# A change to a kernel

A Trainium2 kernel in raw Bass. Each change is traced through the code before it is run; then its result is given, and at the end why.

## The inputs

From the reference program:

~~~python
kernel_name = 'mk_recurrent_d1_jaxref_r2_e43003'
_drawn_inputs = setup_inputs
def setup_inputs(seed: int=0):
    np.random.seed(seed)
    _w = jnp.asarray
    def _L0_attn_setup():
        import jax, jax.numpy as jnp
        import numpy as np
        B, C, L = (64, 256, 2048)
        key = jax.random.key(seed)
        x = jax.random.normal(key, (B, C, L), dtype=jnp.float32)
        return {'x': x}
    _L0_attn_in = _L0_attn_setup()
    def _L0_ffn_setup():
        import jax, jax.numpy as jnp
        import numpy as np
        def sparsemax(z):
            E = z.shape[-1]
            z_sorted = -jnp.sort(-z, axis=-1)
            z_cum = jnp.cumsum(z_sorted, axis=-1)
            k = jnp.arange(1, E + 1, dtype=z.dtype)
            support = 1.0 + k * z_sorted > z_cum
            k_z = jnp.sum(support, axis=-1, keepdims=True)
            tau_sum = jnp.take_along_axis(z_cum, k_z.astype(jnp.int32) - 1, axis=-1)
            tau = (tau_sum - 1.0) / k_z.astype(z.dtype)
            return jnp.maximum(z - tau, 0.0)
        key = jax.random.key(seed)
        ks = jax.random.split(key, 6)
        B, S, D_IN, D_OUT, E, R = (8, 1024, 2048, 2048, 8, 16)
        x = jax.random.normal(ks[0], (B, S, D_IN), dtype=jnp.float32)
        W_base = jax.random.normal(ks[1], (D_OUT, D_IN), dtype=jnp.float32) * D_IN ** (-0.5)
        b_base = jax.random.normal(ks[2], (D_OUT,), dtype=jnp.float32) * 0.01
        W_router = jax.random.normal(ks[3], (E, D_IN), dtype=jnp.float32) * D_IN ** (-0.5)
        b_router = jnp.zeros((E,), dtype=jnp.float32)
        lora_A = jax.random.normal(ks[4], (E, D_IN, R), dtype=jnp.float32) * D_IN ** (-0.5)
        lora_B = jnp.zeros((E, R, D_OUT), dtype=jnp.float32)
        return {'x': x, 'W_base': W_base, 'b_base': b_base, 'W_router': W_router, 'b_router': b_router, 'lora_A': lora_A, 'lora_B': lora_B}
    _L0_ffn_in = _L0_ffn_setup()
    _d = {'L0_attn_x': _L0_attn_in['x'], 'L0_ffn_W_base': _L0_ffn_in['W_base'], 'L0_ffn_b_base': _L0_ffn_in['b_base'], 'L0_ffn_W_router': _L0_ffn_in['W_router'], 'L0_ffn_b_router': _L0_ffn_in['b_router'], 'L0_ffn_lora_A': _L0_ffn_in['lora_A'], 'L0_ffn_lora_B': _L0_ffn_in['lora_B']}
    _x0 = _d['L0_attn_x']
    _d['L0_attn_x'] = jax.random.normal(jax.random.fold_in(jax.random.key(seed), 1), (2, 2048, 2048), dtype=_x0.dtype)
    del _x0
    return _d
def setup_inputs(seed=0):
    import zlib
    import numpy as np
    out = dict(_drawn_inputs(seed))
    spreads = {'L0_ffn_b_router': (0.0, 0.658), 'L0_ffn_lora_B': (0.0, 0.1)}
    factors = {'L0_ffn_b_base': 8.0}
    for name, (base, spread) in spreads.items():
        noise = np.random.default_rng([zlib.crc32(name.encode()), seed]).standard_normal(out[name].shape)
        drawn = base * np.exp(spread * noise) if base else spread * noise
        out[name] = jnp.asarray(drawn.astype(out[name].dtype))
    for name, factor in factors.items():
        out[name] = (out[name] * factor).astype(out[name].dtype)
    return out
~~~

## The kernel

This version passes the check below. Parts that the changes do not touch are left out, as marked.

~~~python
def build(nc, x, W, b_base, Wr, b_router, lora_A, lora_B, out, g_dram):
    from contextlib import ExitStack
    import concourse.bass as bass
    from concourse import mybir
    F32, F16, BF16, U32 = mybir.dt.float32, mybir.dt.float16, mybir.dt.bfloat16, mybir.dt.uint32
    ALU = mybir.AluOpType
    ACT = mybir.ActivationFunctionType
    AX = mybir.AxisListType
    ds = bass.ds
    P = 128
    _, C, L = x.shape
    O = W.shape[0]
    E, _, R = lora_A.shape
    ER = E * R
    KB = L // P
    CH = 512
    NQ = L // CH
    BPQ = CH // P
    HALF = KB // 2
    PAIRS = C // P
    AUG = ER + E
    XS = 2.0 ** 8
    EPS = 1e-5
    AHEAD = 1
    EXP = 1 << 23
    B_PAIRS = 8
    B_STATS = PAIRS // B_PAIRS
    D_STEPS = B_PAIRS
    D_PAIRS = (PAIRS - B_PAIRS) // D_STEPS
    B_TILES = 2 * B_PAIRS
    WT = O // P
    IT_A, IT_R, IT_AT, IT_W = 0, 1, 2, 3
    ITEMS = IT_W + WT
    G_X0 = 0
    G_A = G_X0 + 4
    G_X1 = G_A + 4
    G_AT = G_X1 + 4
    G_W = G_AT + 4
    G_X2 = G_W + 4 * WT
    TB = G_X2 - 4 * 2
    HB = TB - 4
    PX = 8
    xr = x.rearrange("b c l -> (b c) l")
    outr = out.rearrange("b c l -> (b c) l")
    with ExitStack() as ctx:
        def sb(name, shape, dt):
            return ctx.enter_context(nc.sbuf_tensor(name, shape, dt))
        def sem(name):
            return ctx.enter_context(nc.semaphore(name))
        w_hi = sb("w_hi", [P, KB, O], F16)
        w_lo = sb("w_lo", [P, KB, O], F16)
        a_hi = sb("a_hi", [P, KB, AUG], F16)
        a_lo = sb("a_lo", [P, KB, AUG], F16)
        b_lora = sb("b_lora", [ER, O], F32)
        unscale = sb("unscale", [P, O], BF16)
        bias = sb("bias", [P, O], F32)
# ... lines 57 to 60 left out
        xc = sb("xc", [P, 2, CH], F32)
        zs = sb("zs", [P, 2, CH], F32)
        ident = sb("ident", [P, P], F32)
        mean = sb("mean", [P, 2, PAIRS + 1], F32)
        rs = sb("rs", [P, 2, PAIRS + 1], F32)
        rstd = sb("rstd", [P, 2, PAIRS + 1], F32)
        nmr = sb("nmr", [P, 2, PAIRS + 1], F32)
# ... lines 68 to 70 left out
        vare = sb("vare", [P, 2], F32)
        std = sb("std", [P, 2], F32)
        r2 = sb("r2", [P, 2], F32)
        l1 = sb("l1", [P, ITEMS], F32)
        eb = sb("eb", [P, ITEMS], U32)
        sc = sb("sc", [P, ITEMS], U32)
        us = sb("us", [P, ITEMS], U32)
# ... lines 78 to 92 left out
        sp_n = sb("sp_n", [P, 4], F32)
        work = sb("work", [P, 4 * L + 1024], F32)
        stage = [work[:, (2 + k) % 4 * L:((2 + k) % 4 + 1) * L] for k in range(4)]
        a_grouped = bias[:, :]
        diag = [work[:, 4 * L + k * CH:4 * L + (k + 1) * CH] for k in range(2)]
        acc = [work[:, n * L:(n + 1) * L] for n in range(2)]
        xp = [work[:, (2 + n) * L:(3 + n) * L] for n in range(2)]
# ... lines 100 to 106 left out
        zb = [ctx.enter_context(nc.psum_tensor(f"zb{k}", [P, CH], F32)) for k in range(4)]
        tp = [ctx.enter_context(nc.psum_tensor(f"tp{k}", [P, CH], F32)) for k in range(2)]
        hb = ctx.enter_context(nc.psum_tensor("hb", [P, CH], F32))
        hwb = ctx.enter_context(nc.psum_tensor("hwb", [P, CH], F32))
        s_const = sem("s_const")
        s_ident = sem("s_ident")
        s_x0 = sem("s_x0")
        s_item = [sem(f"s_item{k}") for k in range(4)]
        s_ag = sem("s_ag")
        s_l1 = sem("s_l1")
        s_scaled = sem("s_scaled")
        s_at = sem("s_at")
# ... lines 119 to 123 left out
        s_rowu = sem("s_rowu")
        s_var = sem("s_var")
        s_std = sem("s_std")
        s_rstd = sem("s_rstd")
        s_xc = [sem(f"s_xc{k}") for k in range(2)]
        s_xn = sem("s_xn")
        s_tp = sem("s_tp")
# ... lines 131 to 135 left out
        s_hwT = sem("s_hwT")
# ... lines 137 to 139 left out
        s_gst = [sem(f"s_gst{k}") for k in range(2)]
        s_xp = sem("s_xp")
        s_xnp = sem("s_xnp")
        s_acc = sem("s_acc")
# ... lines 144 to 150 left out
        TILES_D = 2 * D_PAIRS
# ... lines 152 to 161 left out
        UNITS = len(units)
# ... lines 163 to 167 left out
        def tile_of(i, t):
            return B_TILES + TILES_D * i + t, B_PAIRS + D_PAIRS * i + t // 2, t % 2
        def next_of(j, n):
            return (j, 1) if n == 0 else (j + 1, 0)
        def rows(n, j):
            return ds(j * P + n * C, P)
        def cols(q):
            return slice(q * CH, (q + 1) * CH)
        def unit_place(i, u):
# ... lines 177 to 181 left out
        block = ctx.enter_context(nc.Block())
        @block.sync
        def _(sp):
            raw0 = [bias[:, :], b_lora[:, :]]
            for n in range(2):
                sp.dma_start(raw0[n], xr[rows(n, 0), :]).then_inc(s_x0, 16)
            sp.dma_start(stage[IT_A].rearrange("p (e v) -> p e v", e=E),
                         lora_A.rearrange("e (p k) r -> p e (k r)", p=P)).then_inc(s_item[IT_A], 16)
            sp.dma_start(stage[IT_R][0:E, :], Wr).then_inc(s_item[IT_R], 16)
            def load_chunk(T, j, n, q, group=None):
                if group is not None:
                    sp.wait_ge(s_tp, group + 1)
                sp.dma_start(xc[:, q % 2, :], xr[rows(n, j), cols(q)]).then_inc(s_xc[q % 2], 16)
            def load_w(m):
                k = (IT_W + m) % 4
                sp.dma_start(stage[k], W[m * P:(m + 1) * P, :]).then_inc(s_item[k], 16)
            load_chunk(0, 0, 0, 0)
            load_chunk(0, 0, 0, 1)
            load_w(0)
            load_chunk(0, 0, 0, 2, G_X0)
            load_chunk(0, 0, 0, 3, G_X0 + 1)
            load_chunk(1, 0, 1, 0, G_X0 + 2)
            load_chunk(1, 0, 1, 1, G_X0 + 3)
            sp.wait_ge(s_ag, 1)
            load_w(1)
            sp.wait_ge(s_rt, 1)
            load_w(2)
            sp.wait_ge(s_var, 1)
            sp.dma_start(b_lora[:, :], lora_B.rearrange("e r o -> (e r) o")).then_inc(s_const, 16)
            sp.dma_start(bias_r[:, :], b_router.rearrange("(a e) -> a e", a=1).to_broadcast([P, E]))\
                .then_inc(s_const, 16)
            sp.wait_ge(s_tp, G_A + 4)
            sp.dma_start(bias[:, :], b_base.rearrange("(a o) -> a o", a=1).to_broadcast([P, O])).then_inc(s_const, 16)
            load_chunk(1, 0, 1, 2, G_X1)
            load_chunk(1, 0, 1, 3, G_X1 + 1)
            load_chunk(2, 1, 0, 0, G_X1 + 2)
            load_chunk(2, 1, 0, 1, G_X1 + 3)
            for m in range(3, WT):
                sp.wait_ge(s_tp, G_AT + 4 * (m - 2))
                load_w(m)
            def load_pair(p, order):
                if not isinstance(order, int) or order > 0:
                    sp.wait_ge(s_acc, AHEAD + order)
                for n in range(2):
                    sp.dma_start(xp[n], xr[rows(n, p), :]).then_inc(s_xp, 16)
            sp.wait_ge(s_tp, G_X2)
            load_pair(1, 0)
            load_chunk(2, 1, 0, 2, G_X2)
            load_chunk(2, 1, 0, 3, G_X2 + 1)
            load_pair(0, 1)
            with sp.Fori(1, B_PAIRS) as i:
                for n in range(2):
                    T = 2 * i + n
# ... lines 235 to 238 left out
            for k in range(2):
                sp.wait_ge(s_gst[k], AHEAD + 16 * B_TILES * 2)
            def load_unit(i, k, ahead=0):
                n, j, q, _ = unit_place(i, units[k])
                b = k % 2
                down = ahead * P
                sp.dma_start(xa[b], xr[down:, :][rows(n, j), cols(q)]).then_inc(s_fl[b], 16)
                sp.dma_start(xo[b], xr[down:, :][rows(1 - n, j), cols(q)]).then_inc(s_fl[b], 16)
                if units[k][0] == "early":
# ... lines 248 to 281 left out
        def _(pool):
            nc.gpsimd.memset(ident[:, :], 0.0).then_inc(s_ident, 1)
            nc.gpsimd.memset(ones[:, :], 1.0).then_inc(s_ident, 1)
            nc.gpsimd.memset(one8[:, :], 1.0).then_inc(s_ident, 1)
            for e in range(E):
                nc.gpsimd.memset(kio[:, e:e + 1], float(e + 1)).then_inc(s_ident, 1)
            for s in (s_hw, s_hwT, s_hwtp, s_z, s_acc, *s_gst, *s_out):
                nc.gpsimd.nop().then_inc(s, AHEAD)
            for tab in (mean, rs):
                nc.gpsimd.memset(tab[:, :, :], 0.0).then_inc(s_ident, 1)
            pool.wait_ge(s_ident, 5 + E)
            nc.gpsimd.affine_select(out=ident[:, :], in_=ident[:, :], compare_op=ALU.not_equal, fill=1.0,
                                    base=0, pattern=[[-1, P]], channel_multiplier=1).then_inc(s_ident, 1)
        IDENT = 6 + E
        def item_dst(w, a, m, q):
            if m >= IT_W:
                return w[:, 4 * q:4 * q + 4, (m - IT_W) * P:(m - IT_W + 1) * P]
            return a[:, 4 * q:4 * q + 4, 0:ER]
        def item_group(m):
            return G_AT if m == IT_AT else G_W + 4 * (m - IT_W)
        def x_group(T):
            return (G_X0, G_X1, G_X2)[T]
        @block.scalar
        def _(act):
            def row_sums(m):
                np_ = E if m == IT_R else P
                if m == IT_AT:
                    act.wait_ge(s_at, 1)
                else:
                    act.wait_ge(s_item[m % 4], 16 * (m // 4 + (m % 4 != IT_AT)))
                if m == IT_AT:
                    spare = a_lo[:, :, 0:ER]
                else:
                    at = (m - IT_W if m >= IT_W else WT - 1) * P
                    spare = w_lo[0:np_, :, at:at + P]
                nc.scalar.activation(spare, stage[m % 4][0:np_, :].rearrange("p (k c) -> p k c", k=KB), ACT.Abs,
                                     accum_out=l1[0:np_, m:m + 1]).then_inc(s_l1, 1)
            def root():
                nc.scalar.activation(std[:, :], vare[:, :], ACT.Sqrt).then_inc(s_std, 1)
            def evacuate(dst, bank, group):
                act.wait_ge(s_tp, group + 1)
                nc.scalar.activation(dst, tp[bank][:, :].rearrange("p (k r) -> p k r", k=4), ACT.Copy)\
                    .then_inc(s_hi, 1)
            def item_hi(m):
                for q in range(4):
                    evacuate(item_dst(w_hi, a_hi, m, q), q % 2, item_group(m) + q)
            def hi_part(n, q, group):
                evacuate(xt_hi[:, n, 4 * q:4 * q + 4, :], q % 2, group)
            def hwT_out(T, n):
                act.wait_ge(s_hwtp, AHEAD + T + 1)
                nc.scalar.activation(hwT[:, n, :], hwb[0:ER, 0:P], ACT.Copy).then_inc(s_hwT, 1)
            def silu(count, b):
                act.wait_ge(s_zb, count + 1)
                nc.scalar.activation(zs[:, b, :], zs[:, b, :], ACT.Silu).then_inc(s_g, 1)
            def store_g(count, b, n, j, q):
                act.wait_ge(s_g, count + 1)
                act.dma_start(g_dram[ds(j * P + n * B_PAIRS * P, P), cols(q)], zs[:, b, :]).then_inc(s_gst[b], 16)
            act.wait_ge(s_var, 1)
            root()
            row_sums(IT_R)
            act.wait_ge(s_rt, 1)
            nc.scalar.activation(a_hi[:, :, ER:AUG], hb[:, 0:P].rearrange("p (k e) -> p k e", e=E), ACT.Copy)\
                .then_inc(s_rhi, 1)
# ... lines 345 to 349 left out
            row_sums(IT_AT)
            item_hi(IT_AT)
            for m in range(IT_W, ITEMS):
                if m + 1 < ITEMS:
                    row_sums(m + 1)
                item_hi(m)
                c, place = divmod(m - IT_W - 4, 4)
                if c == 0 and place < 2:
                    hwT_out(place, place)
                if c >= 1 and place == 0:
                    for n in range(2):
                        silu(2 * (c - 1) + n, n)
                    for n in range(2):
                        store_g(2 * (c - 1) + n, n, n, 0, c - 1)
            def pair_root(order):
                act.wait_ge(s_var, order + 2)
                root()
            def pair_norm(order):
                act.wait_ge(s_rstd, order + 2)
                for n in range(2):
                    nc.scalar.activation(xp[n], xp[n], ACT.Identity, scale=r2[:, n:n + 1],
                                         bias=std[:, n:n + 1]).then_inc(s_xnp, 1)
            for n in range(2):
                silu(4 + n, n)
            for n in range(2):
                store_g(4 + n, n, n, 0, 2)
            pair_root(0)
            pair_norm(0)
            act.wait_ge(s_z, AHEAD + 7)
            for q in range(4):
                hi_part(0, q, G_X2 + q)
            for n in range(2):
                silu(6 + n, n)
            for n in range(2):
                store_g(6 + n, n, n, 0, 3)
            pair_root(1)
            pair_norm(1)
            with act.Fori(1, B_PAIRS) as i:
                for n in range(2):
                    T = 2 * i + n
                    p = B_STATS * i + n
                    def hi(q):
                        hi_part(1 - n, q, TB + 4 * (T + 1) + q)
                    pair_root(p)
                    pair_norm(p)
                    act.wait_ge(s_z, AHEAD + 4 * T)
                    hi(0)
                    hi(1)
# ... lines 398 to 407 left out
                    store_g(4 * T + 3, 1, n, i, 3)
            act.wait_ge(s_d, 1)
            nc.scalar.activation(ex[:, :], ex[:, :], ACT.Exp).then_inc(s_e, 1)
            def norm_unit(i, k):
# ... lines 412 to 435 left out
                    def norms(group):
                        for k in group:
                            norm_unit(i, k)
                    def hi(q):
                        hi_part(1 - n, q, TB + PX + 4 * (T + 1) + q)
# ... lines 441 to 457 left out
        def _(dve):
            v = nc.vector
            def row_stats(src):
                for n in range(2):
                    for q in range(NQ):
                        v.bn_stats(bn[:, n, q, :], src[n][:, cols(q)])
                dve.drain()
                for n in range(2):
                    v.bn_aggr(mv[:, n, :], bn[:, n, :, :])
                dve.drain()
                v.tensor_scalar(vare[:, :], mv[:, :, 1], EPS, None, ALU.add).then_inc(s_var, 1)
            def row_tables(j, count):
                dve.wait_ge(s_std, count)
                v.reciprocal(r2[:, :], std[:, :])
                dve.drain()
                v.scalar_tensor_tensor(out=std[:, :], in0=mv[:, :, 0], scalar=-1.0, in1=r2[:, :],
                                       op0=ALU.mult, op1=ALU.mult)
                v.tensor_copy(mean[:, :, ds(j, 1)].rearrange("p n a -> p (n a)"), mv[:, :, 0])
                v.tensor_scalar(rs[:, :, ds(j, 1)].rearrange("p n a -> p (n a)"), r2[:, :], XS, None, ALU.mult)
                v.tensor_copy(rstd[:, :, ds(j, 1)].rearrange("p n a -> p (n a)"), r2[:, :])
                dve.drain()
                v.tensor_copy(nmr[:, :, ds(j, 1)].rearrange("p n a -> p (n a)"), std[:, :]).then_inc(s_rstd, 1)
            def scale_item(m):
                np_ = E if m == IT_R else P
                one = slice(m, m + 1)
                dve.wait_ge(s_l1, {IT_R: 1, IT_W: 2, IT_AT: 3}.get(m, m))
                v.tensor_scalar(l1[0:np_, one], l1[0:np_, one], 2.0 ** -100, None, ALU.max)
                dve.drain()
                v.tensor_scalar(eb[0:np_, one], l1[0:np_, one].bitcast(U32), 0xFF * EXP, None, ALU.bitwise_and)
                dve.drain()
                v.tensor_scalar(sc[0:np_, one], eb[0:np_, one], -1.0, float((2 * 127 + 14) * EXP), ALU.mult, ALU.add)
                v.tensor_scalar(us[0:np_, one], eb[0:np_, one], float(-(14 + 8) * EXP), None, ALU.add)
                dve.drain()
                v.tensor_scalar(isc[0:np_, one], sc[0:np_, one].bitcast(F32), XS, None, ALU.mult)
                v.tensor_scalar(stage[m % 4][0:np_, :], stage[m % 4][0:np_, :], sc[0:np_, one].bitcast(F32), None,
                                ALU.mult).then_inc(s_scaled, 1)
            def norm_chunk(T, j, n, q):
                dve.wait_ge(s_xc[q % 2], 16 * (2 * T + q // 2 + 1))
                v.tensor_scalar(xc[:, q % 2, :], xc[:, q % 2, :], mean[:, n, ds(j, 1)], rs[:, n, ds(j, 1)],
                                ALU.subtract, ALU.mult).then_inc(s_xn, 1)
            def split(dst, hi, bank, count):
                dve.wait_ge(s_hi, count)
                v.tensor_tensor(dst, tp[bank][:, :].rearrange("p (k r) -> p k r", k=4), hi, ALU.subtract)\
                    .then_inc(s_lo, 1)
            def lo_part(n, q, count):
                split(xt_lo[:, n, 4 * q:4 * q + 4, :], xt_hi[:, n, 4 * q:4 * q + 4, :], q % 2, count)
            def item_lo(m):
                for q in range(4):
                    split(item_dst(w_lo, a_lo, m, q), item_dst(w_hi, a_hi, m, q), q % 2, item_group(m) + q + 1 - 4)
            def build_diag(slot, columns):
                for a, (col, np_) in enumerate(columns):
                    v.tensor_scalar(slot[0:np_, a * P:a * P + np_], ident[0:np_, 0:np_], col, None, ALU.mult)
                dve.drain()
                v.memset(sp_n[:, :], 0.0).then_inc(s_diag, 1)
            def build_rows(c):
                if c:
                    dve.wait_ge(s_row, 2 * c + 1)
                for k, table in enumerate((us[:, :].bitcast(F32), isc[:, :])):
                    build_diag(diag[k], [(table[:, IT_W + 4 * c + a:IT_W + 4 * c + a + 1], P) for a in range(4)])
            def read_rows(c):
                dve.wait_ge(s_row, 2 * c + 2)
                v.tensor_copy(unscale[:, cols(c)], hwb[:, :]).then_inc(s_rowu, 1)
                dve.wait_ge(s_row, 2 * c + 3)
                v.tensor_tensor(b_lora[:, cols(c)], b_lora[:, cols(c)], hb[:, :], ALU.mult).then_inc(s_rowu, 1)
            dve.wait_ge(s_x0, 32)
            row_stats([bias[:, :], b_lora[:, :]])
            dve.wait_ge(s_ident, IDENT)
            row_tables(0, 1)
            dve.drain()
            scale_item(IT_R)
            norm_chunk(0, 0, 0, 0)
            norm_chunk(0, 0, 0, 1)
            dve.wait_ge(s_item[IT_A], 16)
            v.tensor_copy(a_grouped.rearrange("p (k e r) -> p k e r", k=KB, e=E),
                          stage[IT_A].rearrange("p (e k r) -> p k e r", e=E, k=KB)).then_inc(s_ag, 1)
            dve.wait_ge(s_rhi, 1)
            v.tensor_tensor(a_lo[:, :, ER:AUG], hb[:, 0:P].rearrange("p (k e) -> p k e", e=E),
                            a_hi[:, :, ER:AUG], ALU.subtract).then_inc(s_rowu, 1)
            for q in range(4):
                lo_part(0, q, G_X0 + q + 1)
                if q < 2:
                    norm_chunk(0, 0, 0, q + 2)
            norm_chunk(1, 0, 1, 0)
            norm_chunk(1, 0, 1, 1)
            at = stage[IT_AT].rearrange("a (p k) -> a k p", k=KB)
            for q in range(4):
                dve.wait_ge(s_tp, G_A + q + 1)
                v.tensor_copy(at[:, 4 * q:4 * q + 4, :], tp[q % 2][:, :].rearrange("p (k o) -> p k o", k=4))\
                    .then_inc(s_lo, 1)
            dve.drain()
            v.memset(sp_n[:, :], 0.0).then_inc(s_at, 1)
            for q in range(4):
                lo_part(1, q, G_X1 + q + 1 - 4)
                if q < 2:
                    norm_chunk(1, 0, 1, q + 2)
            scale_item(IT_AT)
            scale_item(IT_W)
            dve.drain()
            build_diag(diag[0], [(us[:, IT_AT:IT_AT + 1].bitcast(F32), P), (us[0:E, IT_R:IT_R + 1].bitcast(F32), E)])
            item_lo(IT_AT)
            dve.wait_ge(s_row, 1)
            v.tensor_copy(unscale_aug[:, :], hb[:, 0:AUG]).then_inc(s_rowu, 1)
            dve.drain()
            def mix_h(T):
                dve.wait_ge(s_h, T + 1)
                dve.wait_ge(s_hwtp, AHEAD + T)
                v.tensor_tensor(haug[:, :], hb[:, 0:AUG], unscale_aug[:, :], ALU.mult)
                dve.drain()
                v.tensor_tensor(sp_z[:, :], haug[:, ER:AUG], bias_r[:, :], ALU.add)
                dve.drain()
                v.max(sp_s[:, :], sp_z[:, :])
                dve.drain()
                v.tensor_tensor_scan(sp_c[:, :], one8[:, :], sp_s[:, :], 0.0, ALU.mult, ALU.add)
                v.tensor_tensor(sp_k[:, :], sp_s[:, :], kio[:, :], ALU.mult)
                dve.drain()
                v.scalar_tensor_tensor(out=sp_u[:, :], in0=sp_k[:, :], scalar=1.0, in1=sp_c[:, :],
                                       op0=ALU.add, op1=ALU.is_gt, accum_out=sp_n[:, 0:1])
                dve.drain()
                v.scalar_tensor_tensor(out=sp_v[:, :], in0=sp_s[:, :], scalar=1.0, in1=sp_u[:, :],
                                       op0=ALU.mult, op1=ALU.mult, accum_out=sp_n[:, 1:2])
                v.reciprocal(sp_n[:, 2:3], sp_n[:, 0:1])
                dve.drain()
                v.tensor_scalar(sp_n[:, 3:4], sp_n[:, 1:2], -1.0, sp_n[:, 2:3], ALU.add, ALU.mult)
                dve.drain()
                v.tensor_scalar(sp_w[:, :], sp_z[:, :], sp_n[:, 3:4], 0.0, ALU.subtract, ALU.max)
                dve.drain()
                v.tensor_tensor(hw[:, :].rearrange("p (e r) -> p e r", e=E),
                                haug[:, 0:ER].rearrange("p (e r) -> p e r", e=E),
                                sp_w[:, :].rearrange("p (e a) -> p e a", a=1).to_broadcast([P, E, R]),
                                ALU.mult).then_inc(s_hw, 1)
            def z_out(chunks):
                for count, bank, q, b in chunks:
                    dve.wait_ge(s_z, AHEAD + count + 1)
                    v.tensor_tensor(zs[:, b, :], zb[bank][:, :], unscale[:, cols(q)], ALU.mult).then_inc(s_zused, 1)
                dve.drain()
                for count, bank, q, b in chunks:
                    v.tensor_tensor(zs[:, b, :], zs[:, b, :], bias[:, cols(q)], ALU.add).then_inc(s_zb, 1)
            def first_z_out(c):
                for n in range(2):
                    if c:
                        dve.wait_ge(s_gst[n], AHEAD + 16 * c)
                z_out([(2 * c + n, 2 * (c % 2) + n, c, n) for n in range(2)])
            def g_stored(T, q):
                dve.wait_ge(s_gst[q % 2], AHEAD + 16 * (2 * T + q // 2))
            dve.wait_ge(s_const, 48)
            for m in range(IT_W, ITEMS):
                c, place = divmod(m - IT_W - 4, 4)
                if m + 1 < ITEMS:
                    scale_item(m + 1)
                if place == 2:
                    dve.drain()
                    build_rows(c + 1)
                if c == 0 and place < 2:
                    mix_h(place)
                item_lo(m)
                if c >= 1 and place == 0:
                    first_z_out(c - 1)
                if place == 3:
                    read_rows(c + 1)
            first_z_out(2)
            dve.wait_ge(s_tp, G_X2)
            v.memset(acc[0], 0.0)
            v.memset(acc[1], 0.0)
            dve.drain()
            def pair_stats(p, order):
                dve.wait_ge(s_xp, 32 * order + 32)
                row_stats(xp)
                row_tables(p, order + 2)
            def pair_sums(order, half):
                part = slice(half * 1024, half * 1024 + 1024)
                if half == 0:
                    dve.wait_ge(s_xnp, 2 * order + 2)
                v.tensor_tensor(dtmp, xp[1][:, part], xp[0][:, part], ALU.subtract)
                dve.drain()
                v.tensor_tensor(xp[0][:, part], xp[0][:, part], dtmp, ALU.mult)
                v.tensor_tensor(xp[1][:, part], xp[1][:, part], dtmp, ALU.mult)
                dve.drain()
                v.tensor_tensor(acc[0][:, part], acc[0][:, part], xp[0][:, part], ALU.add)
                last = v.tensor_tensor(acc[1][:, part], acc[1][:, part], xp[1][:, part], ALU.subtract)
                if half == 1:
                    dve.drain()
                    v.memset(sp_v[:, :], 0.0).then_inc(s_acc, 1)
            pair_stats(1, 0)
            dve.drain()
            norm_chunk(2, 1, 0, 0)
            norm_chunk(2, 1, 0, 1)
            pair_sums(0, 0)
            lo_part(0, 0, HB + 4 * 2 + 1)
            norm_chunk(2, 1, 0, 2)
            lo_part(0, 1, HB + 4 * 2 + 2)
            norm_chunk(2, 1, 0, 3)
            pair_sums(0, 1)
            lo_part(0, 2, HB + 4 * 2 + 3)
            lo_part(0, 3, HB + 4 * 2 + 4)
            first_z_out(3)
            pair_stats(0, 1)
            pair_sums(1, 0)
            pair_sums(1, 1)
            with dve.Fori(1, B_PAIRS) as i:
                for n in range(2):
                    T = 2 * i + n
                    nj, nn = next_of(i, n)
                    p = B_STATS * i + n
                    def lo(q):
                        lo_part(nn, q, HB + 4 * (T + 1) + q + 1)
# ... lines 663 to 694 left out
            def p_row(g):
                dve.wait_ge(s_tp, TB + 4 * (B_TILES + 1) + g + 1)
                v.tensor_copy(prow[g // NQ][:, cols(g % NQ)], tp[g % 2][:, :]).then_inc(s_lo, 1)
# ... lines 698 to 734 left out
                    def lo(q):
                        lo_part(nn, q, HB + 4 * (T + 1) + q + 1)
# ... lines 737 to 755 left out
        def _(pe):
            mm = nc.tensor.matmul
            def transpose_group(bank, src, group):
                if not isinstance(group, int) or group >= 2:
                    pe.wait_ge(s_lo, group - 1)
                for a in range(4):
                    last = nc.tensor.transpose(tp[bank][:, a * P:(a + 1) * P], src[:, a * P:(a + 1) * P], ident[:, :])
                last.then_inc(s_tp, 1)
            def transpose_chunk(T, q, group):
                pe.wait_ge(s_xn, 4 * T + q + 1)
                transpose_group(q % 2, xc[:, q % 2, :], group)
            def passes(n, k):
                return ((xt_hi[:, n, k, :], 0), (xt_hi[:, n, k, :], 1), (xt_lo[:, n, k, :], 0))
            def hidden(n):
                for k in range(KB):
                    for a, (lhs, w) in enumerate(passes(n, k)):
                        last = mm(hb[:, 0:AUG], lhs, (a_hi, a_lo)[w][:, k, :], start=(k == 0 and a == 0),
                                  stop=(k == KB - 1 and a == 2))
                last.then_inc(s_h, 1)
            def base(bank, n, c, ks):
                for k in ks:
                    for a, (lhs, w) in enumerate(passes(n, k)):
                        mm(zb[bank][:, :], lhs, (w_hi, w_lo)[w][:, k, cols(c)], start=(k == 0 and a == 0), stop=False)
            def lora(bank, n, c):
                mm(zb[bank][:, :], hwT[:, n, :], b_lora[:, cols(c)], start=False, stop=True).then_inc(s_z, 1)
            def transpose_hw(T):
                pe.wait_ge(s_hw, AHEAD + T + 1)
                pe.wait_ge(s_hwT, AHEAD + T)
                nc.tensor.transpose(hwb[0:ER, 0:P], hw[:, :], ident[:, :]).then_inc(s_hwtp, 1)
            def item_group_pe(m, q):
                if q == 0:
                    pe.wait_ge(s_scaled, 2 if m == IT_AT else m - IT_W + 3)
                transpose_group(q % 2, stage[m % 4][:, 4 * q * P:4 * (q + 1) * P], item_group(m) + q)
            def make_rows(c):
                for k, bank in enumerate((hwb, hb)):
                    pe.wait_ge(s_diag, 2 + 2 * c + k)
                    mm(bank[:, :], ones[:, :], diag[k], start=True, stop=True).then_inc(s_row, 1)
            pe.wait_ge(s_ident, IDENT)
            pe.wait_ge(s_scaled, 1)
            for k in range(KB):
                last = nc.tensor.transpose(hb[:, k * E:(k + 1) * E], stage[IT_R][0:E, k * P:(k + 1) * P],
                                           ident[0:E, 0:E])
            last.then_inc(s_rt, 1)
            for q in range(4):
                transpose_chunk(0, q, G_X0 + q)
            pe.wait_ge(s_ag, 1)
            for q in range(4):
                transpose_group(q % 2, a_grouped[:, 4 * q * P:4 * (q + 1) * P], G_A + q)
            for q in range(4):
                transpose_chunk(1, q, G_X1 + q)
            for q in range(4):
                item_group_pe(IT_AT, q)
            pe.wait_ge(s_diag, 1)
            pe.wait_ge(s_rowu, 1)
            mm(hb[:, 0:ER], ones[:, :], diag[0][:, 0:ER], start=True, stop=True)
            mm(hb[:, ER:AUG], ones[0:E, :], diag[0][0:E, P:P + E], start=True, stop=True).then_inc(s_row, 1)
            for m in range(IT_W, IT_W + 4):
                for q in range(4):
                    item_group_pe(m, q)
            pe.wait_ge(s_rowu, 2)
            make_rows(0)
            pe.wait_ge(s_rowu, 4)
            hidden(0)
            for c in range(NQ - 1):
                banks = [2 * (c % 2) + n for n in range(2)]
                if c == 2:
                    pe.wait_ge(s_zused, 2)
                for place in range(4):
                    for q in range(4):
                        item_group_pe(IT_W + 4 * (c + 1) + place, q)
                        for n in range(2):
                            base(banks[n], n, c, [4 * place + q])
                    if c == 0 and place < 2:
                        transpose_hw(place)
                        if place == 0:
                            hidden(1)
                if c == 0:
                    pe.wait_ge(s_hwT, AHEAD + 2)
                make_rows(c + 1)
                pe.wait_ge(s_rowu, 2 + 2 * (c + 1))
                for n in range(2):
                    lora(banks[n], n, c)
            pe.wait_ge(s_rowu, 2 + 2 * NQ)
            pe.wait_ge(s_zused, 4)
            base(2, 0, 3, range(KB))
            lora(2, 0, 3)
# ... lines 842 to 845 left out
            def tile(T, n, px):
                def next_chunk(q):
                    transpose_chunk(T + 1, q, TB + px + 4 * (T + 1) + q)
                def bank_free(c):
                    pe.wait_ge(s_zused, 4 * T + c - 3)
                pe.wait_ge(s_lo, TB + px + 4 * T + 4)
                pe.wait_ge(s_hw, AHEAD + T)
                hidden(n)
# ... lines 854 to 889 left out
def kernel(L0_attn_x, L0_ffn_W_base, L0_ffn_b_base, L0_ffn_W_router, L0_ffn_b_router, L0_ffn_lora_A, L0_ffn_lora_B):
# ... lines 891 to 900 left out
    args = [nc.dram_tensor(k, a.shape, mybir.dt.from_np(a.dtype), kind="ExternalInput").ap() for k, a in ins.items()]
    shape = ins["in_x"].shape
    out = nc.dram_tensor("out_0", shape, mybir.dt.float32, kind="ExternalOutput").ap()
    g_dram = nc.dram_tensor("g_early", (shape[1], shape[2]), mybir.dt.float32, kind="Internal").ap()
# ... lines 905 to 908 left out
~~~

## The check

Each version is built for the chip and then run in the instruction-level simulator with its race detector on. The run must end, and the outputs must be finite and agree with the reference within bounds. A version can fail by a data race, a semaphore race, a deadlock, NaN or inf, wrong values, a read of memory that it has not written, or a refusal by the build. The simulator fills memory that was never written with NaN and refuses most reads of bytes that still belong to an earlier tile. The race detector takes semaphore waits and drains, with what follows from them, as order. Queue order serves between TensorE's matmuls and transposes, except in the row-tile case below; on another engine it does not order a compute instruction's write after an earlier compute instruction's read, whatever the distance. It also counts as data races, when nothing orders them, two engines on one PSUM bank and 32-partition quadrant, reads included; two matmuls from different row tiles of one tiling mode into one bank and quadrant; and two Pool instructions in which different Q7 cores both read or both write the same 16 partitions, the cores being counted from each operand's start partition. A wait on an engine's compute instruction covers its earlier compute instructions. Most reads of SBUF or PSUM bytes last written under another tensor's name are refused, padding included.

## Change 1, to the kernel above

~~~diff
--- before.py
+++ after.py
@@ -71,7 +71,7 @@
         vare = sb("vare", [P, 2], F32)
         std = sb("std", [P, 2], F32)
         r2 = sb("r2", [P, 2], F32)
-        l1 = sb("l1", [P, ITEMS], F32)
+        l1 = sb("l1", [P, 2, ITEMS], F32)
         eb = sb("eb", [P, ITEMS], U32)
         sc = sb("sc", [P, ITEMS], U32)
         us = sb("us", [P, ITEMS], U32)
@@ -93,7 +93,7 @@
         sp_n = sb("sp_n", [P, 4], F32)
         work = sb("work", [P, 4 * L + 1024], F32)
         stage = [work[:, (2 + k) % 4 * L:((2 + k) % 4 + 1) * L] for k in range(4)]
-        a_grouped = bias[:, :]
+        a_grouped, *raw0 = [w_hi[:, 2 * k:2 * k + 2, :].rearrange("p k o -> p (k o)").bitcast(F32) for k in range(3)]
         diag = [work[:, 4 * L + k * CH:4 * L + (k + 1) * CH] for k in range(2)]
         acc = [work[:, n * L:(n + 1) * L] for n in range(2)]
         xp = [work[:, (2 + n) * L:(3 + n) * L] for n in range(2)]
@@ -182,7 +182,6 @@
         block = ctx.enter_context(nc.Block())
         @block.sync
         def _(sp):
-            raw0 = [bias[:, :], b_lora[:, :]]
             for n in range(2):
                 sp.dma_start(raw0[n], xr[rows(n, 0), :]).then_inc(s_x0, 16)
             sp.dma_start(stage[IT_A].rearrange("p (e v) -> p e v", e=E),
@@ -195,37 +194,29 @@
             def load_w(m):
                 k = (IT_W + m) % 4
                 sp.dma_start(stage[k], W[m * P:(m + 1) * P, :]).then_inc(s_item[k], 16)
-            load_chunk(0, 0, 0, 0)
-            load_chunk(0, 0, 0, 1)
             load_w(0)
-            load_chunk(0, 0, 0, 2, G_X0)
-            load_chunk(0, 0, 0, 3, G_X0 + 1)
-            load_chunk(1, 0, 1, 0, G_X0 + 2)
-            load_chunk(1, 0, 1, 1, G_X0 + 3)
             sp.wait_ge(s_ag, 1)
             load_w(1)
             sp.wait_ge(s_rt, 1)
             load_w(2)
-            sp.wait_ge(s_var, 1)
             sp.dma_start(b_lora[:, :], lora_B.rearrange("e r o -> (e r) o")).then_inc(s_const, 16)
             sp.dma_start(bias_r[:, :], b_router.rearrange("(a e) -> a e", a=1).to_broadcast([P, E]))\
                 .then_inc(s_const, 16)
-            sp.wait_ge(s_tp, G_A + 4)
-            sp.dma_start(bias[:, :], b_base.rearrange("(a o) -> a o", a=1).to_broadcast([P, O])).then_inc(s_const, 16)
-            load_chunk(1, 0, 1, 2, G_X1)
-            load_chunk(1, 0, 1, 3, G_X1 + 1)
-            load_chunk(2, 1, 0, 0, G_X1 + 2)
-            load_chunk(2, 1, 0, 1, G_X1 + 3)
             for m in range(3, WT):
                 sp.wait_ge(s_tp, G_AT + 4 * (m - 2))
                 load_w(m)
+                if m == 4:
+                    sp.dma_start(bias[:, :], b_base.rearrange("(a o) -> a o", a=1).to_broadcast([P, O]))\
+                        .then_inc(s_const, 16)
+                    for q in range(2):
+                        load_chunk(2, 1, 0, q)
             def load_pair(p, order):
-                if not isinstance(order, int) or order > 0:
-                    sp.wait_ge(s_acc, AHEAD + order)
+                sp.wait_ge(s_acc, AHEAD + order)
                 for n in range(2):
                     sp.dma_start(xp[n], xr[rows(n, p), :]).then_inc(s_xp, 16)
-            sp.wait_ge(s_tp, G_X2)
-            load_pair(1, 0)
+            for n in range(2):
+                sp.wait_ge(s_tp, G_X2 - 4 * (2 - n))
+                sp.dma_start(xp[n], xr[rows(n, 1), :]).then_inc(s_xp, 16)
             load_chunk(2, 1, 0, 2, G_X2)
             load_chunk(2, 1, 0, 3, G_X2 + 1)
             load_pair(0, 1)
@@ -303,19 +294,22 @@
             return (G_X0, G_X1, G_X2)[T]
         @block.scalar
         def _(act):
-            def row_sums(m):
+            def row_sums(m, halves=(0, 1)):
                 np_ = E if m == IT_R else P
-                if m == IT_AT:
-                    act.wait_ge(s_at, 1)
-                else:
-                    act.wait_ge(s_item[m % 4], 16 * (m // 4 + (m % 4 != IT_AT)))
-                if m == IT_AT:
-                    spare = a_lo[:, :, 0:ER]
-                else:
-                    at = (m - IT_W if m >= IT_W else WT - 1) * P
-                    spare = w_lo[0:np_, :, at:at + P]
-                nc.scalar.activation(spare, stage[m % 4][0:np_, :].rearrange("p (k c) -> p k c", k=KB), ACT.Abs,
-                                     accum_out=l1[0:np_, m:m + 1]).then_inc(s_l1, 1)
+                if 0 in halves:
+                    if m == IT_AT:
+                        act.wait_ge(s_at, 1)
+                    else:
+                        act.wait_ge(s_item[m % 4], 16 * (m // 4 + (m % 4 != IT_AT)))
+                for h in halves:
+                    part = slice(h * HALF, (h + 1) * HALF)
+                    if m == IT_AT:
+                        spare = a_lo[:, part, 0:ER]
+                    else:
+                        at = (m - IT_W if m >= IT_W else WT - 1) * P
+                        spare = w_lo[0:np_, part, at:at + P]
+                    nc.scalar.activation(spare, stage[m % 4][0:np_, :].rearrange("p (k c) -> p k c", k=KB)[:, part, :],
+                                         ACT.Abs, accum_out=l1[0:np_, h, m:m + 1]).then_inc(s_l1, 1)
             def root():
                 nc.scalar.activation(std[:, :], vare[:, :], ACT.Sqrt).then_inc(s_std, 1)
             def evacuate(dst, bank, group):
@@ -325,6 +319,8 @@
             def item_hi(m):
                 for q in range(4):
                     evacuate(item_dst(w_hi, a_hi, m, q), q % 2, item_group(m) + q)
+                    if q % 2 == 1 and m + 2 < ITEMS:
+                        row_sums(m + 2, (q // 2,))
             def hi_part(n, q, group):
                 evacuate(xt_hi[:, n, 4 * q:4 * q + 4, :], q % 2, group)
             def hwT_out(T, n):
@@ -350,8 +346,6 @@
             row_sums(IT_AT)
             item_hi(IT_AT)
             for m in range(IT_W, ITEMS):
-                if m + 1 < ITEMS:
-                    row_sums(m + 1)
                 item_hi(m)
                 c, place = divmod(m - IT_W - 4, 4)
                 if c == 0 and place < 2:
@@ -361,29 +355,27 @@
                         silu(2 * (c - 1) + n, n)
                     for n in range(2):
                         store_g(2 * (c - 1) + n, n, n, 0, c - 1)
-            def pair_root(order):
-                act.wait_ge(s_var, order + 2)
+            def pair_root(p):
+                act.wait_ge(s_var, p + 1)
                 root()
-            def pair_norm(order):
-                act.wait_ge(s_rstd, order + 2)
+            def pair_norm(order, scale=r2, offset=std):
                 for n in range(2):
-                    nc.scalar.activation(xp[n], xp[n], ACT.Identity, scale=r2[:, n:n + 1],
-                                         bias=std[:, n:n + 1]).then_inc(s_xnp, 1)
+                    nc.scalar.activation(xp[n], xp[n], ACT.Identity, scale=scale[:, n:n + 1],
+                                         bias=offset[:, n:n + 1]).then_inc(s_xnp, 1)
+            pair_root(1)
             for n in range(2):
                 silu(4 + n, n)
-            for n in range(2):
                 store_g(4 + n, n, n, 0, 2)
-            pair_root(0)
+            act.wait_ge(s_rstd, 2)
             pair_norm(0)
             act.wait_ge(s_z, AHEAD + 7)
             for q in range(4):
                 hi_part(0, q, G_X2 + q)
             for n in range(2):
                 silu(6 + n, n)
-            for n in range(2):
                 store_g(6 + n, n, n, 0, 3)
-            pair_root(1)
-            pair_norm(1)
+            act.wait_ge(s_xp, 64)
+            pair_norm(1, rstd[:, :, 0], nmr[:, :, 0])
             with act.Fori(1, B_PAIRS) as i:
                 for n in range(2):
                     T = 2 * i + n
@@ -391,6 +383,7 @@
                     def hi(q):
                         hi_part(1 - n, q, TB + 4 * (T + 1) + q)
                     pair_root(p)
+                    act.wait_ge(s_rstd, p + 1)
                     pair_norm(p)
                     act.wait_ge(s_z, AHEAD + 4 * T)
                     hi(0)
@@ -477,22 +470,31 @@
                 v.tensor_copy(rstd[:, :, ds(j, 1)].rearrange("p n a -> p (n a)"), r2[:, :])
                 dve.drain()
                 v.tensor_copy(nmr[:, :, ds(j, 1)].rearrange("p n a -> p (n a)"), std[:, :]).then_inc(s_rstd, 1)
-            def scale_item(m):
+            def scale_of(m):
                 np_ = E if m == IT_R else P
                 one = slice(m, m + 1)
-                dve.wait_ge(s_l1, {IT_R: 1, IT_W: 2, IT_AT: 3}.get(m, m))
-                v.tensor_scalar(l1[0:np_, one], l1[0:np_, one], 2.0 ** -100, None, ALU.max)
-                dve.drain()
-                v.tensor_scalar(eb[0:np_, one], l1[0:np_, one].bitcast(U32), 0xFF * EXP, None, ALU.bitwise_and)
+                dve.wait_ge(s_l1, 2 * {IT_R: 1, IT_W: 2, IT_AT: 3}.get(m, m))
+                v.tensor_scalar(l1[0:np_, 0, one], l1[0:np_, 0, one], l1[0:np_, 1, one], 2.0 ** -100, ALU.add, ALU.max)
+                dve.drain()
+                v.tensor_scalar(eb[0:np_, one], l1[0:np_, 0, one].bitcast(U32), 0xFF * EXP, None, ALU.bitwise_and)
                 dve.drain()
                 v.tensor_scalar(sc[0:np_, one], eb[0:np_, one], -1.0, float((2 * 127 + 14) * EXP), ALU.mult, ALU.add)
                 v.tensor_scalar(us[0:np_, one], eb[0:np_, one], float(-(14 + 8) * EXP), None, ALU.add)
                 dve.drain()
                 v.tensor_scalar(isc[0:np_, one], sc[0:np_, one].bitcast(F32), XS, None, ALU.mult)
-                v.tensor_scalar(stage[m % 4][0:np_, :], stage[m % 4][0:np_, :], sc[0:np_, one].bitcast(F32), None,
-                                ALU.mult).then_inc(s_scaled, 1)
+            def scale_half(m, h):
+                np_ = E if m == IT_R else P
+                half = stage[m % 4][0:np_, h * L // 2:(h + 1) * L // 2]
+                v.tensor_scalar(half, half, sc[0:np_, m:m + 1].bitcast(F32), None, ALU.mult).then_inc(s_scaled, 1)
+            def scale_item(m):
+                scale_of(m)
+                scale_half(m, 0)
+                scale_half(m, 1)
+            def norm_raw(n, q):
+                v.tensor_scalar(xc[:, q % 2, :], raw0[n][:, cols(q)], mean[:, n, 0:1], rs[:, n, 0:1],
+                                ALU.subtract, ALU.mult).then_inc(s_xn, 1)
             def norm_chunk(T, j, n, q):
-                dve.wait_ge(s_xc[q % 2], 16 * (2 * T + q // 2 + 1))
+                dve.wait_ge(s_xc[q % 2], 16 * (2 * (T - 2) + q // 2 + 1))
                 v.tensor_scalar(xc[:, q % 2, :], xc[:, q % 2, :], mean[:, n, ds(j, 1)], rs[:, n, ds(j, 1)],
                                 ALU.subtract, ALU.mult).then_inc(s_xn, 1)
             def split(dst, hi, bank, count):
@@ -501,9 +503,14 @@
                     .then_inc(s_lo, 1)
             def lo_part(n, q, count):
                 split(xt_lo[:, n, 4 * q:4 * q + 4, :], xt_hi[:, n, 4 * q:4 * q + 4, :], q % 2, count)
-            def item_lo(m):
+            def item_lo(m, between):
                 for q in range(4):
                     split(item_dst(w_lo, a_lo, m, q), item_dst(w_hi, a_hi, m, q), q % 2, item_group(m) + q + 1 - 4)
+                    if q < 3 and m + 1 < ITEMS:
+                        scale_of(m + 1) if q == 0 else scale_half(m + 1, q - 1)
+                    for slot, work_, *args in between:
+                        if slot == q:
+                            work_(*args)
             def build_diag(slot, columns):
                 for a, (col, np_) in enumerate(columns):
                     v.tensor_scalar(slot[0:np_, a * P:a * P + np_], ident[0:np_, 0:np_], col, None, ALU.mult)
@@ -520,13 +527,13 @@
                 dve.wait_ge(s_row, 2 * c + 3)
                 v.tensor_tensor(b_lora[:, cols(c)], b_lora[:, cols(c)], hb[:, :], ALU.mult).then_inc(s_rowu, 1)
             dve.wait_ge(s_x0, 32)
-            row_stats([bias[:, :], b_lora[:, :]])
+            row_stats(raw0)
             dve.wait_ge(s_ident, IDENT)
             row_tables(0, 1)
             dve.drain()
             scale_item(IT_R)
-            norm_chunk(0, 0, 0, 0)
-            norm_chunk(0, 0, 0, 1)
+            norm_raw(0, 0)
+            norm_raw(0, 1)
             dve.wait_ge(s_item[IT_A], 16)
             v.tensor_copy(a_grouped.rearrange("p (k e r) -> p k e r", k=KB, e=E),
                           stage[IT_A].rearrange("p (e k r) -> p k e r", e=E, k=KB)).then_inc(s_ag, 1)
@@ -536,9 +543,9 @@
             for q in range(4):
                 lo_part(0, q, G_X0 + q + 1)
                 if q < 2:
-                    norm_chunk(0, 0, 0, q + 2)
-            norm_chunk(1, 0, 1, 0)
-            norm_chunk(1, 0, 1, 1)
+                    norm_raw(0, q + 2)
+            norm_raw(1, 0)
+            norm_raw(1, 1)
             at = stage[IT_AT].rearrange("a (p k) -> a k p", k=KB)
             for q in range(4):
                 dve.wait_ge(s_tp, G_A + q + 1)
@@ -549,12 +556,11 @@
             for q in range(4):
                 lo_part(1, q, G_X1 + q + 1 - 4)
                 if q < 2:
-                    norm_chunk(1, 0, 1, q + 2)
+                    norm_raw(1, q + 2)
             scale_item(IT_AT)
-            scale_item(IT_W)
             dve.drain()
             build_diag(diag[0], [(us[:, IT_AT:IT_AT + 1].bitcast(F32), P), (us[0:E, IT_R:IT_R + 1].bitcast(F32), E)])
-            item_lo(IT_AT)
+            item_lo(IT_AT, [])
             dve.wait_ge(s_row, 1)
             v.tensor_copy(unscale_aug[:, :], hb[:, 0:AUG]).then_inc(s_rowu, 1)
             dve.drain()
@@ -592,37 +598,29 @@
                 dve.drain()
                 for count, bank, q, b in chunks:
                     v.tensor_tensor(zs[:, b, :], zs[:, b, :], bias[:, cols(q)], ALU.add).then_inc(s_zb, 1)
-            def first_z_out(c):
-                for n in range(2):
-                    if c:
-                        dve.wait_ge(s_gst[n], AHEAD + 16 * c)
-                z_out([(2 * c + n, 2 * (c % 2) + n, c, n) for n in range(2)])
+            def first_z_out(c, n):
+                if c:
+                    dve.wait_ge(s_gst[n], AHEAD + 16 * c)
+                z_out([(2 * c + n, 2 * (c % 2) + n, c, n)])
             def g_stored(T, q):
                 dve.wait_ge(s_gst[q % 2], AHEAD + 16 * (2 * T + q // 2))
             dve.wait_ge(s_const, 48)
             for m in range(IT_W, ITEMS):
                 c, place = divmod(m - IT_W - 4, 4)
-                if m + 1 < ITEMS:
-                    scale_item(m + 1)
+                between = []
+                if c == 0 and place < 2:
+                    between.append((1, mix_h, place))
+                if c >= 1 and place < 2:
+                    between.append((1, first_z_out, c - 1, place))
                 if place == 2:
-                    dve.drain()
-                    build_rows(c + 1)
-                if c == 0 and place < 2:
-                    mix_h(place)
-                item_lo(m)
-                if c >= 1 and place == 0:
-                    first_z_out(c - 1)
+                    between.append((3, build_rows, c + 1))
                 if place == 3:
-                    read_rows(c + 1)
-            first_z_out(2)
-            dve.wait_ge(s_tp, G_X2)
-            v.memset(acc[0], 0.0)
-            v.memset(acc[1], 0.0)
-            dve.drain()
+                    between.append((3, read_rows, c + 1))
+                item_lo(m, between)
             def pair_stats(p, order):
                 dve.wait_ge(s_xp, 32 * order + 32)
                 row_stats(xp)
-                row_tables(p, order + 2)
+                row_tables(p, p + 1)
             def pair_sums(order, half):
                 part = slice(half * 1024, half * 1024 + 1024)
                 if half == 0:
@@ -641,6 +639,12 @@
             dve.drain()
             norm_chunk(2, 1, 0, 0)
             norm_chunk(2, 1, 0, 1)
+            first_z_out(2, 0)
+            first_z_out(2, 1)
+            dve.wait_ge(s_tp, G_X2)
+            v.memset(acc[0], 0.0)
+            v.memset(acc[1], 0.0)
+            dve.drain()
             pair_sums(0, 0)
             lo_part(0, 0, HB + 4 * 2 + 1)
             norm_chunk(2, 1, 0, 2)
@@ -649,8 +653,8 @@
             pair_sums(0, 1)
             lo_part(0, 2, HB + 4 * 2 + 3)
             lo_part(0, 3, HB + 4 * 2 + 4)
-            first_z_out(3)
-            pair_stats(0, 1)
+            first_z_out(3, 0)
+            first_z_out(3, 1)
             pair_sums(1, 0)
             pair_sums(1, 1)
             with dve.Fori(1, B_PAIRS) as i:
@@ -784,14 +788,14 @@
                 nc.tensor.transpose(hwb[0:ER, 0:P], hw[:, :], ident[:, :]).then_inc(s_hwtp, 1)
             def item_group_pe(m, q):
                 if q == 0:
-                    pe.wait_ge(s_scaled, 2 if m == IT_AT else m - IT_W + 3)
+                    pe.wait_ge(s_scaled, 4 if m == IT_AT else 2 * (m - IT_W + 3))
                 transpose_group(q % 2, stage[m % 4][:, 4 * q * P:4 * (q + 1) * P], item_group(m) + q)
             def make_rows(c):
                 for k, bank in enumerate((hwb, hb)):
                     pe.wait_ge(s_diag, 2 + 2 * c + k)
                     mm(bank[:, :], ones[:, :], diag[k], start=True, stop=True).then_inc(s_row, 1)
             pe.wait_ge(s_ident, IDENT)
-            pe.wait_ge(s_scaled, 1)
+            pe.wait_ge(s_scaled, 2)
             for k in range(KB):
                 last = nc.tensor.transpose(hb[:, k * E:(k + 1) * E], stage[IT_R][0:E, k * P:(k + 1) * P],
                                            ident[0:E, 0:E])
@@ -825,14 +829,14 @@
                         item_group_pe(IT_W + 4 * (c + 1) + place, q)
                         for n in range(2):
                             base(banks[n], n, c, [4 * place + q])
+                        if place == 3 and q == 1:
+                            if c == 0:
+                                pe.wait_ge(s_hwT, AHEAD + 2)
+                            make_rows(c + 1)
                     if c == 0 and place < 2:
                         transpose_hw(place)
                         if place == 0:
                             hidden(1)
-                if c == 0:
-                    pe.wait_ge(s_hwT, AHEAD + 2)
-                make_rows(c + 1)
-                pe.wait_ge(s_rowu, 2 + 2 * (c + 1))
                 for n in range(2):
                     lora(banks[n], n, c)
             pe.wait_ge(s_rowu, 2 + 2 * NQ)
~~~

### Trace

1. Hunks in order.
 - `l1` becomes `[P, 2, ITEMS]`.
 - `a_grouped` and `raw0` become float32 views of `w_hi`, not of `bias` and `b_lora`.
 - SP loses the chunk loads of tiles 0 and 1 and the waits on `s_var` and on `G_A + 4`. The `bias` load and two chunk loads move into the `load_w` loop at `m == 4`. The first pair load is split over two `s_tp` waits.
 - ACT: `row_sums` by halves, two items ahead, inside `item_hi`. `pair_root` and `pair_norm` are recounted, and the second pair uses `rstd`/`nmr` of row block 0.
 - DVE: `scale_of`, `scale_half`, `norm_raw`, `item_lo` with `between`, `first_z_out` per n. The acc memsets move and `pair_stats(0, 1)` goes.
 - PE: `s_scaled` counts double, `make_rows` moves to place 3, q 1, and the `s_rowu` wait before `lora` goes.

2. New views. `w_hi[:, 2 * k:2 * k + 2, :]` holds 4096 float16, which is 2048 float32 per partition, the size that `raw0[n]` and `a_grouped` need. The three views take k rows 0..5 of `w_hi`. The DMA writes `raw0` and DVE waits `s_x0` 32. `a_grouped` is written by DVE, and PE waits `s_ag`. All this is under the name `w_hi`, so the name rule holds. Does ACT overwrite these rows too soon? The first `w_hi` write is `evacuate` for item 3, which waits `s_tp` for G_W + 1 = 17. PE got there through groups 4..7 (reads of `a_grouped`) and groups 8..11, each behind `s_xn`, which `norm_raw` increments. The overwrite is ordered.

3. `xc` reuse without DMA. `norm_raw(0, 2)` writes slot 0 after `lo_part(0, 0)`, which waits `s_hi` 1. ACT incremented that after `s_tp` 1, so PE has read slot 0. `norm_raw(1, 0)` and `norm_raw(1, 1)` follow `lo_part(0, 3)`, and `norm_raw(1, 2)` follows `lo_part(1, 0)`. All are closed by the same chain.

4. `l1` by halves. The count is 2 per item, in the order IT_R, IT_W, IT_AT, 4, 5, and so on. The IT_W call is in left-out lines (345 to 349), but the old constants 1, 2, 3 fix its place. `item_hi(2)` adds item 4, reaching `s_l1` 8, and `scale_of(4)` waits 2 * 4 = 8. The pointer scalar `l1[0:np_, 1, one]` is `[np, 1]` float32 in SBUF, which the Trainium skill allows on the Vector engine. `sc` and `us` are followed by a drain before their readers.

5. `s_scaled`. IT_R gives 2, IT_AT 4, and item 3 (now scaled inside `item_lo(IT_AT)`) 6. PE waits 2, 4 and 2 * (0 + 3) = 6. The counts agree.

6. Could the moved `bias` load be late for its waiter? DVE still has `dve.wait_ge(s_const, 48)` directly before `for m in range(IT_W, ITEMS)`. The three printed increments of 16 are `b_lora`, `bias_r` and `bias`, so 48 needs the `bias` DMA. SP now issues that only after `load_w(4)`, behind `sp.wait_ge(s_tp, G_AT + 4 * (m - 2))`. The constants are G_X0 0, G_A 4, G_X1 8, G_AT 12, G_W 16. At m = 3 the wait is 16; at m = 4 it is 20.

7. Can `s_tp` reach 20 while DVE waits? PE counts groups from 0, so 20 needs groups 16..19, all of item 3. `transpose_group` has `pe.wait_ge(s_lo, group - 1)`: group 16 needs 15, group 17 needs 16, group 18 needs 17.
 DVE's `s_lo` increments before the `s_const` wait are four from `lo_part(0, ...)`, four from the `at` copies, four from `lo_part(1, ...)` and four from `item_lo(IT_AT, [])`, making 16. The 17th is the first split of `item_lo(3, ...)`, after the wait.

8. Is there a head start or another source? The Pool loop that adds AHEAD names `s_hw, s_hwT, s_hwtp, s_z, s_acc, *s_gst, *s_out`; neither `s_lo`, `s_tp` nor `s_const` is there. The `s_hi` counts agree with this numbering: `item_lo(3)` at q 0 waits 16 + 1 - 4 = 13, after twelve earlier evacuations. PE therefore runs groups 16 and 17, `s_tp` becomes 18, and group 18 waits for `s_lo` 17. SP waits for `s_tp` 20 with `s_const` at 32. DVE waits for 48. ACT waits for `s_tp` 19 after its q 1 evacuation and `row_sums(5, (0,))`. The cycle DVE → SP → PE → DVE closes.
 Before the change, `bias` waited only `s_tp` G_A + 4 = 8, which precedes all of this.

9. Does the approach to that point stall or race earlier? `load_w(1)` waits `s_ag`, `load_w(2)` waits `s_rt`, and the `b_lora` load needs no wait because `raw0` no longer lives there. `load_w(3)` waits 16, which PE reaches after IT_AT. DVE's `s_row` 1 before the wait comes from PE's small matmuls, which need `s_diag` 1 and `s_rowu` 1, both already given. Nothing in the printed lines fails sooner.

10. The remaining places, briefly. The removed `s_rowu` wait: `lora(1)` follows `make_rows(2)`, whose `s_diag` 6 comes from `build_rows(2)` on DVE, after `read_rows(1)` in that queue. A wait on an engine's compute instruction covers its earlier compute instructions, so `b_lora` is scaled, and `lora(0)` is covered by `s_rowu` 4. For `build_rows`, `us` has a drain in `scale_of`, and `isc` is read by the second `build_diag` after the drain in the first. The second pair's norm uses `rstd`/`nmr` columns 0, written by `row_tables(0, 1)`. These places hold, though the run does not get to them.

11. Weighing. The one fault is the three-way wait of steps 6 to 8, and it does not depend on timing: every schedule leaves SP at 20 against 18, PE at 17 against 16, and DVE at 48 against 32. The left-out lines cannot easily change it, since all three `s_const` sources and the order of SP are printed. The forecast is a deadlock at the third transpose group of the first weight item.

Verdict before the run: it deadlocks (chance of passing: 3 in 100).

### Result

The version deadlocked.

~~~text
DeadlockException: Deadlock detected!
simulate(): machine quiescent with 33 timeline(s) still parked — deadlock:
  core 0 I-1348: parked on SemWait { wait: SyncWait { sync_type: semaphore, id: 100, ant_name: Some("s_const"), wait_mode: sem_ge_imm, wait_value: Some(48), wait_reg: None }, receive_overhead_ns: 11 }
  core 0 I-2796: parked on SemWait { wait: SyncWait { sync_type: semaphore, id: 125, ant_name: Some("s_lo"), wait_mode: sem_ge_imm, wait_value: Some(17), wait_reg: None }, receive_overhead_ns: 29 }
  core 0 I-4984: parked on SemWait { wait: SyncWait { sync_type: semaphore, id: 96, ant_name: Some("barrier_Pool_Activation_PE_DVE_SP_gather"), wait_mode: sem_ge_imm, wait_value: Some(4), wait_reg: None }, receive_overhead_ns: 8 }
  core 0 I-573: parked on SemWait { wait: SyncWait { sync_type: semaphore, id: 123, ant_name: Some("s_tp"), wait_mode: sem_ge_imm, wait_value: Some(19), wait_reg: None }, receive_overhead_ns: 8 }
[cut]
~~~

## Trying a fix

Steps 6 to 8 found it: `s_const` 48 is DVE's wait, `s_lo` 17 PE's, `s_tp` 19 ACT's; SP's 20 falls in the cut. `bias` must load at `m == 3`, behind 16. The same slip: ACT's `silu(1, 1)` at item 11 needs `first_z_out(0, 1)` at item 12.

~~~diff
--- before.py
+++ after.py
@@ -206,5 +206,5 @@
                 sp.wait_ge(s_tp, G_AT + 4 * (m - 2))
                 load_w(m)
-                if m == 4:
+                if m == 3:
                     sp.dma_start(bias[:, :], b_base.rearrange("(a o) -> a o", a=1).to_broadcast([P, O]))\
                         .then_inc(s_const, 16)
@@ -351,5 +351,5 @@
                 if c == 0 and place < 2:
                     hwT_out(place, place)
-                if c >= 1 and place == 0:
+                if c >= 1 and place == 1:
                     for n in range(2):
                         silu(2 * (c - 1) + n, n)
~~~

`s_tp` 16 needs only `s_lo` 14, which DVE gives before its wait; by then PE has read both `xc` slots. At item 11, ACT would hold `s_hi` at 48 waiting for `s_zb` 2, while DVE needs `s_hi` 49 first. Place 1 puts both `silu` calls after item 12's evacuations, and the stores still precede their next `s_gst` waiters at items 15 and 16. The left-out PE and loop lines remain the main risk. Chance of passing: 83 in 100.

The patched version passed the check.

The pass confirms that both edits together leave no deadlock or race; no run had only one, and none was on a chip. The patch cures both cycles, but orders more than needed: `silu(0, 0)` now waits behind `item_hi(12)`; `place < 2` with one call each would not. "must load at `m == 3`" is false: by the code, a separate semaphore for `bias`, awaited in `first_z_out`, with `s_const` awaited only to 32, also serves. "needs only `s_lo` 14" omits `s_ag` 1, `s_xn` 8 and `s_scaled` 4, which DVE also gives before its wait.

## Why change 1 failed

The rule is in the code: a wait must not precede, on its own queue, work that its increment needs. In the base kernel, the last wait in front of the `bias` load was for `s_tp` `G_A + 4` = 8, groups that come before every weight item's transposes. A chip would hang too (not run), since the Trainium skill names unsatisfiable semaphore waits as a cause of hangs.

The trace in hindsight. The forecast was right, by the real cause. Steps 6 to 8 decided it; their counts hold.

Step 11 is false in "The one fault is the three-way wait": there are two. The unchanged ACT lines with `silu(2 * (c - 1) + n, n)` for both n at place 0 were not traced against `first_z_out`, which the change spread over places 0 and 1. By the code they would deadlock; no run reached them unpatched. The patched version does not have that cycle.

Step 4's place for IT_W, and the first eight evacuations behind steps 3 and 8, rest on left-out lines; the parks at `s_lo` 17 and `s_tp` 19 fit them. The first result left step 10's places unsettled; the patched version ran through them and passed.

To carry over. When a DMA is moved later in its queue but its completion is still awaited early, alone or in a shared total, follow the new wait in front of the DMA back to the waiting engine's own later increments. When one engine's work is split over loop trips, check that its consumer on another engine does not wait for the later part ahead of work of its own that the producer needs before giving it.
